# A change to a kernel

A Trainium2 kernel in Tile for eight cores. Each change is traced through the code before it is run; then its result is given, and at the end why.

## The inputs

From the reference program:

~~~python
kernel_name = 'mk_early_fusion_d1_tok_img768_r4_b1e296'
~~~

The reference program's inputs, by name, type and shape, before any split over the cores:

~~~text
x: bfloat16 [16, 64, 64, 3]
txt: bfloat16 [16, 128, 192]
L0_tok_gamma: bfloat16 [3840]
L0_tok_beta: bfloat16 [3840]
L0_tok_W: bfloat16 [3840, 192]
L0_tok_b: bfloat16 [192]
L0_attn_w_attn: bfloat16 [192, 576]
L0_attn_b_attn: bfloat16 [576]
L0_attn_w_proj: bfloat16 [192, 192]
L0_attn_b_proj: bfloat16 [192]
L0_ffn_router_w: bfloat16 [8, 192]
L0_ffn_w1: bfloat16 [8, 192, 768]
L0_ffn_w2: bfloat16 [8, 768, 192]
~~~

## The kernel

This version passes the check below. Parts that the changes do not touch are left out, as marked.

~~~python
from concourse import mybir, bass
from concourse.masks import make_identity
from concourse.replica_groups import PhysicalAddress, get_dma_mask_from_physical, logical_to_physical_core_id
BF = mybir.dt.bfloat16
F32 = mybir.dt.float32
ALU = mybir.AluOpType
ACTF = mybir.ActivationFunctionType
AX = mybir.AxisListType
SH = ("core_a", "core_b", "hbm")
def input_shard_spec():
    return {"x": (SH, None, None, None), "txt": (SH, None, None)}
def kernel(tc, ins, outs):
    nc = tc.nc
    V, A, G, PE, SP = nc.vector, nc.scalar, nc.gpsimd, nc.tensor, nc.sync
    x, txt = ins["x"], ins["txt"]
    out = outs[0]
    with (
        tc.sbuf_pool(name="const", bufs=1) as cp,
        tc.sbuf_pool(name="wt", bufs=1) as wp,
        tc.sbuf_pool(name="work", bufs=1) as sp,
        tc.sbuf_pool(name="small", bufs=4) as sm,
        tc.psum_pool(name="ps", bufs=1) as pp,
    ):
        def psum(tag, shape, bufs, dt=F32):
            return pp.tile(shape, dt, name=tag, tag=tag, bufs=bufs)
        FRONT = tc.manual_schedule(engines={mybir.EngineType.PE, mybir.EngineType.DVE, mybir.EngineType.Activation, mybir.EngineType.Pool, mybir.EngineType.SP})
        FRONT.__enter__()
        T = sp.tile([32, 18, 54], BF, name="T")
        Wt = wp.tile([128, 2, 15, 192], BF, name="Wt")
# ... lines 30 to 41 left out
        G.dma_start(out=T[4:32, 0, 3:51], in_=xr[0:7, 15].rearrange("a (j f) -> a j f", j=4))
        G.dma_start(out=T[0:28, 17, 3:51], in_=xr[1:8, 0].rearrange("a (j f) -> a j f", j=4))
        idf = cp.tile([128, 128], F32, name="idf")
        make_identity(nc, idf[:])
        gT = cp.tile([128, 2, 15], BF, name="gT")
        bT = cp.tile([128, 2, 15], BF, name="bT")
        G.dma_start(out=gT[:], in_=ins["L0_tok_gamma"].rearrange("(h p s) -> p h s", h=2, p=128))
        G.dma_start(out=bT[:], in_=ins["L0_tok_beta"].rearrange("(h p s) -> p h s", h=2, p=128))
        ht = sp.tile([128, 2, 192], BF, name="ht")
        SP.dma_start(out=ht[:].rearrange("p i d -> p (i d)"), in_=txt.rearrange("b (q i) d -> (b q) (i d)", i=2))
        SP.dma_start(out=Wt[:, 0, 8:15], in_=Wv[:, 0, 8:15])
        wz = cp.tile([128, 512], BF, name="wz")
        V.memset(wz[:], 0.0)
        pTs = [psum("S", [128, 2, 512], 2) for _ in range(2)]
        def warm(cols, pw=None):
            if pw is None:
                pw = psum("m", [128, 512], 2)
            while cols > 0:
                n = min(cols, 512)
                PE.matmul(out=pw[:, 0:n], lhsT=wz[:, 0:128], rhs=wz[:, 0:n], start=True, stop=True)
                cols -= n
        pw0 = psum("O", [128, 512], 1)
        warm(512 * 10, pw0)
        wa = wp.tile([128, 576], BF, name="wa")
        wb = wp.tile([65, 576], BF, name="wb")
        tokb = cp.tile([1, 192], BF, name="tokb")
# ... lines 68 to 73 left out
        wpj = wp.tile([128, 3, 192], BF, name="wpj")
        rw = cp.tile([8, 192], BF, name="rw")
        w1a = wp.tile([128, 8, 768], BF, name="w1a")
        w1b = wp.tile([128, 8, 384], BF, name="w1b")
        w2 = wp.tile([128, 8, 6, 192], BF, name="w2")
        V.memset(wpj[:], 0.0)
        cw = cp.tile([32, 18, 18, 3], BF, name="cw")
        V.memset(cw[:], 1.0)
        V.memset(cw[:, 1:17, 1:17, :], 4.0)
        eps = cp.tile([128, 3], F32, name="eps")
# ... lines 84 to 86 left out
        xB = sp.tile([65, 2, 160], BF, name="xB")
        V.memset(xB[64:65], 1.0)
        xiB = sp.tile([65, 4, 32], BF, name="xiB")
        V.memset(xiB[64:65], 1.0)
        ones1 = cp.tile([1, 32], BF, name="ones1")
# ... lines 92 to 94 left out
        idb = cp.tile([128, 128], BF, name="idb")
        V.tensor_copy(out=idb[:], in_=idf[:])
        seam = cp.tile([32, 2], F32, name="seam")
        for u in range(2):
            V.tensor_reduce(out=seam[:, u : u + 1], in_=idf[0:32, 0:32].rearrange("p (b i j) -> p b i j", b=2, i=4)[:, :, 1 - u : 4 - u, :], axis=AX.XYZ, op=ALU.add)
        Tn = sp.tile([32, 3, 18, 48], BF, name="Tn")
        V.tensor_copy(out=Tn[:, 1, 1:17], in_=T[:, 1:17, 3:51])
        V.tensor_copy(out=Tn[:, 0, 1:17], in_=T[:, 1:17, 0:48])
        A.copy(out=Tn[:, 2, 1:17], in_=T[:, 1:17, 6:54])
        for u in range(2):
            V.tensor_scalar(out=T[:, 17 * u], in0=T[:, 17 * u], scalar1=seam[:, u : u + 1], scalar2=None, op0=ALU.mult)
        V.tensor_copy(out=Tn[:, 1, 0:18:17], in_=T[:, 0:18:17, 3:51])
        Tw = sp.tile([32, 972], F32, name="Tw")
        Tq = sp.tile([32, 972], F32, name="Tq")
        s1 = sm.tile([32, 1], F32, name="s1")
        s2 = sm.tile([32, 1], F32, name="s2")
        Tf = T[:].rearrange("p a b -> p (a b)")
        G.tensor_tensor(out=Tw[:], in0=Tf, in1=cw[:].rearrange("p a b c -> p (a b c)"), op=ALU.mult)
        gb = cp.tile([128, 30, 2, 16], BF, name="gb")
        G.tensor_copy(out=gb[:, :, 0], in_=gT[:].rearrange("p h s -> p (h s)").unsqueeze(2).to_broadcast([128, 30, 16]))
        G.tensor_copy(out=gb[:, :, 1], in_=bT[:].rearrange("p h s -> p (h s)").unsqueeze(2).to_broadcast([128, 30, 16]))
        DYX = [(1, 1), (1, 0), (1, 2), (0, 1), (2, 1)]
        ORD = [0, 1, 2, 3, 4]
# ... lines 118 to 124 left out
        def norm_stats(h, P, mv):
            st = sm.tile([128, 6], F32, name="st")
            V.bn_stats(out=st[:P], in_=h)
            V.bn_aggr(out=mv, in_=st[:P])
        def rstd(rs, var, P, k):
            ln = sm.tile([128, 3], F32, name="ln")
            n = var.shape[1]
            A.activation(out=ln[:P, 0:n], in_=var, func=ACTF.Ln, bias=eps[:P, k : k + 1])
            A.activation(out=rs, in_=ln[:P, 0:n], func=ACTF.Exp, scale=-0.5)
        def normed(o, h, mean, rs):
            V.tensor_scalar(out=o, in0=h, scalar1=mean, scalar2=rs, op0=ALU.subtract, op1=ALU.mult)
        xA = sp.tile([128, 2, 160], BF, name="xA")
        mvt = sm.tile([128, 2, 2], F32, name="mvt")
        rst_ = sm.tile([128, 2], F32, name="rst_")
# ... lines 139 to 141 left out
        tokT = sp.tile([128, 2, 15, 32], BF, name="tokT")
        def tok_evac(h):
            V.tensor_tensor(out=tokT[:, h], in0=pTs[h][:, 0].bitcast(BF)[:, 0:480].rearrange("p (k t) -> p k t", k=15), in1=gT[:, h, :].unsqueeze(2).to_broadcast([128, 15, 32]), op=ALU.mult)
        pbt = psum("Z", [128, 512], 1)
        def tok_const(h):
            for n in range(15 * h, 15 * h + 15):
                j = n % 4
                PE.matmul(out=pbt[32 * j : 32 * j + 32, 0:192], lhsT=gb[:, n].rearrange("p a b -> p (a b)"), rhs=Wt[:, h, n % 15], start=n < 4, stop=n >= 26, tile_position=(0, 32 * j))
        def tok_mm(h):
            for n in range(15 * h, 15 * h + 15):
                j = n % 4
                PE.matmul(out=pk[32 * j : 32 * j + 32, 0:192], lhsT=tokT[:, h, n % 15], rhs=Wt[:, h, n % 15], start=n < 4, stop=n >= 26, tile_position=(0, 32 * j))
        tok_evac(0)
        xns = []
        for i in range(2):
            xn = sm.tile([128, 192], BF, name="xn")
# ... lines 158 to 160 left out
        S4 = cp.tile([128, 32], BF, name="S4")
# ... lines 162 to 166 left out
        wqa = wp.tile([128, 2, 12, 2, 16], BF, name="wqa")
        wqb = wp.tile([65, 2, 12, 2, 16], BF, name="wqb")
# ... lines 169 to 178 left out
        qT = sp.tile([128, 3, 288], BF, name="qT")
        kT = sp.tile([128, 3, 256], BF, name="kT")
        def qk(pq, t, g, rhsA, rhsB):
            PE.matmul(out=pq, lhsT=wqa[:, t, 4 * g : 4 * g + 4].rearrange("p h u d -> p (h u d)"), rhs=rhsA, start=True, stop=False)
            PE.matmul(out=pq, lhsT=wqb[:, t, 4 * g : 4 * g + 4].rearrange("p h u d -> p (h u d)"), rhs=rhsB, start=False, stop=True)
        def text_qk(g, t, e=None):
            pq = psum("m", [128, 512], 2)
            qk(pq[:, 0:256], t, g, xA[:, :, 0:128], xB[:, :, 0:128])
            dst = (qT, kT)[t][:, g, 0:256]
            A.copy(out=dst, in_=pq[:, 0:256])
        junk = sp.tile([32, 972], BF, name="junk")
        A.activation(out=junk[:], in_=Tw[:], func=ACTF.Identity, scale=-1.0 / 3840.0, accum_out=s1[:])
# ... lines 191 to 193 left out
        V.scalar_tensor_tensor(out=Tq[:], in0=Tw[:], scalar=-1.0 / 3840.0, in1=Tf, op0=ALU.mult, op1=ALU.mult, accum_out=s2[:])
        tok_const(1)
        betw = sp.tile([128, 192], BF, name="betw")
        A.copy(out=betw[:], in_=pbt[:, 0:192])
        def text_v(b):
            pv = psum("m", [128, 512], 2)
            PE.matmul(out=pv[:, 0:192], lhsT=xA[:, b, 0:128], rhs=wa[:, 384:576], start=True, stop=False)
            PE.matmul(out=pv[:, 0:192], lhsT=xB[:, b, 0:128], rhs=wb[:, 384:576], start=False, stop=True)
            return pv
        def v_evac(b, pv):
            V.tensor_copy(out=vt[:, b, :, 0:16], in_=pv[:, 0:192].rearrange("p (h d) -> p h d", h=12))
        Pt = sp.tile([128, 2, 4, 3, 128], BF, name="Pt")
# ... lines 206 to 220 left out
        var = sm.tile([32, 1], F32, name="var")
        V.scalar_tensor_tensor(out=var[:], in0=s1[:], scalar=s1[:], in1=s2[:], op0=ALU.mult, op1=ALU.add)
        V.tensor_scalar(out=var[:], in0=var[:], scalar1=-1.0, scalar2=0.0, op0=ALU.mult, op1=ALU.max)
        rsx = sm.tile([32, 1], F32, name="rsx")
        tok_mm(1)
        tokp = sp.tile([128, 192], BF, name="tokp")
        A.copy(out=tokp[:], in_=pk[:, 0:192])
        lnx = sm.tile([32, 1], F32, name="lnx")
        A.activation(out=lnx[:], in_=var[:], func=ACTF.Ln, bias=eps[:32, 1:2])
        pc = psum("Z", [128, 512], 1)
        PE.matmul(out=pc[0:32, 0:192], lhsT=S4[:, 0:1].to_broadcast([128, 32]), rhs=betw[:], start=True, stop=True)
        PE.matmul(out=pc[0:32, 192:384], lhsT=S4[:, 16:17].to_broadcast([128, 32]), rhs=betw[:], start=True, stop=False)
        PE.matmul(out=pc[0:32, 192:384], lhsT=ones1[:], rhs=tokb[:], start=False, stop=True)
        gbs = sp.tile([32, 384], F32, name="gbs")
        A.copy(out=gbs[:], in_=pc[0:32, 0:384])
        pi = psum("O", [128, 512], 1)
        PE.matmul(out=pi[0:32, 0:192], lhsT=S4[:], rhs=tokp[:], start=True, stop=True)
        A.activation(out=rsx[:], in_=lnx[:], func=ACTF.Exp, scale=-0.5)
# ... lines 239 to 242 left out
        hx = sp.tile([32, 192], F32, name="hx")
        V.scalar_tensor_tensor(out=hx[:], in0=gbs[:, 0:192], scalar=s1[:], in1=pi[0:32, 0:192], op0=ALU.mult, op1=ALU.add)
        hi = sp.tile([32, 192], F32, name="hi")
        V.scalar_tensor_tensor(out=hi[:], in0=hx[:], scalar=rsx[:], in1=gbs[:, 192:384], op0=ALU.mult, op1=ALU.add)
        text_qk(2, 0)
        text_qk(2, 1)
        mvi = sm.tile([32, 2], F32, name="mvi")
        rsi = sm.tile([32, 1], F32, name="rsi")
# ... lines 251 to 266 left out
        hi2 = sp.tile([128, 2, 192], BF, name="hi2")
        G.memset(hi2[32:64], 0.0)
        G.memset(hi2[64:128], 0.0)
        vt = sp.tile([128, 2, 12, 32], BF, name="vt")
        G.memset(vt[:, :, :, 16:32], 1.0)
        on32 = cp.tile([128, 128], BF, name="on32")
        G.memset(on32[:], 1.0)
        onbd = cp.tile([128, 4, 32], BF, name="onbd")
        vbd = sp.tile([128, 3, 4, 32], BF, name="vbd")
        kbd = sp.tile([128, 3, 4, 32], BF, name="kbd")
        qbd = sp.tile([128, 3, 4, 32], BF, name="qbd")
        imgb = cp.tile([128, 2], F32, name="imgb")
        V.tensor_reduce(out=imgb[:], in_=idf[:].rearrange("p (j b m) -> p b j m", j=4, b=2), axis=AX.XY, op=ALU.add)
        V.tensor_scalar(out=imgb[:], in0=imgb[:], scalar1=1e6, scalar2=-1000010.0, op0=ALU.mult, op1=ALU.add)
        bm = cp.tile([128, 2, 4], F32, name="bm")
        V.tensor_reduce(out=bm[:, 0], in_=idf[:].rearrange("p (j m) -> p j m", j=4), axis=AX.X, op=ALU.add)
        V.tensor_reduce(out=bm[:, 1], in_=idf[:].rearrange("p (j m) -> p j m", j=4)[:, :, 0:16], axis=AX.X, op=ALU.add)
        G.tensor_copy(out=onbd[:], in_=bm[:, 0].unsqueeze(2).to_broadcast([128, 4, 32]))
        G.tensor_copy(out=vbd[:, :, :, 16:32], in_=bm[:, 0].unsqueeze(1).unsqueeze(3).to_broadcast([128, 3, 4, 16]))
        xni = sm.tile([32, 192], BF, name="xni")
        normed(xni[:], hi[:], mvi[:, 0:1], rsi[:])
# ... lines 288 to 296 left out
        xiA = sp.tile([128, 4, 32], BF, name="xiA")
        rwA = cp.tile([128, 8], BF, name="rwA")
        rwB = cp.tile([128, 8], BF, name="rwB")
        G.memset(rwB[0:64], 0.0)
        pt = psum("Z", [128, 2, 128], 1, BF)
        PE.transpose(out=pt[:, 0, 0:32], in_=xni[:, 0:128], identity=idb[0:32, 0:32])
        PE.transpose(out=pt[0:64, 1, 0:32], in_=xni[:, 128:192], identity=idb[0:32, 0:32])
        V.tensor_copy(out=xiA[:], in_=pt[:, 0, 0:32].unsqueeze(1).to_broadcast([128, 4, 32]))
        V.tensor_copy(out=xiB[0:64], in_=pt[0:64, 1, 0:32].unsqueeze(1).to_broadcast([64, 4, 32]))
        v_evac(1, pvs[1])
        warm(256, pwO)
        text_s(1, 0)
        pqi = psum("O", [128, 512], 1)
        for t in (1, 0):
            for g in range(3):
                o = 96 * t + 32 * g
                qk(pqi[:, o : o + 32], t, g, xiA[:, 0], xiB[:, 0])
        V.tensor_tensor(out=qbd[:], in0=pqi[:, 0:96].rearrange("p (g s) -> p g s", g=3).unsqueeze(2).to_broadcast([128, 3, 4, 32]), in1=bm[:, 1].unsqueeze(1).unsqueeze(3).to_broadcast([128, 3, 4, 32]), op=ALU.mult)
        V.tensor_tensor(out=kbd[:], in0=pqi[:, 96:192].rearrange("p (g s) -> p g s", g=3).unsqueeze(2).to_broadcast([128, 3, 4, 32]), in1=bm[:, 1].unsqueeze(1).unsqueeze(3).to_broadcast([128, 3, 4, 32]), op=ALU.mult)
        V.tensor_copy(out=qT[:, :, 256:288], in_=pqi[:, 0:96].rearrange("p (g s) -> p g s", g=3))
        pvi = psum("Z", [128, 512], 1)
        PE.matmul(out=pvi[:, 0:192], lhsT=xiA[:].rearrange("p j t -> p (j t)"), rhs=wa[:, 384:576], start=True, stop=False)
        PE.matmul(out=pvi[:, 0:192], lhsT=xiB[:].rearrange("p j t -> p (j t)"), rhs=wb[:, 384:576], start=False, stop=True)
        V.tensor_tensor(out=vbd[:, :, :, 0:16], in0=pvi[:, 0:192].rearrange("p (g j d) -> p g j d", g=3, j=4), in1=bm[:, 0].unsqueeze(1).unsqueeze(3).to_broadcast([128, 3, 4, 16]), op=ALU.mult)
        text_s(1, 1)
        warm(384)
        pOs, pZs = [None] * 2, [None] * 2
        def text_pv(b):
            pOs[b] = pO = psum("S", [128, 2, 512], 2)[:, 0]
            for g in range(3):
                for j in range(4):
                    PE.matmul(out=pO[32 * j : 32 * j + 32, 128 * g : 128 * g + 128], lhsT=vt[:, b, 4 * g + j], rhs=Pt[:, b, j, g], start=g == 0, stop=False, tile_position=(0, 32 * j))
        def text_z(b):
            pZs[b] = pZ = psum("Zm"[b], [128, 512], 1 + b)
            for j in range(4):
                PE.matmul(out=pZ[32 * j : 32 * j + 32, 0:384], lhsT=on32[:, 0:32], rhs=Pt[:, b, j].rearrange("p g s -> p (g s)"), start=True, stop=False, tile_position=(0, 32 * j))
        Pq = sp.tile([128, 2, 3, 4, 16], BF, name="Pq")
        Pi = sp.tile([128, 2, 432], BF, name="Pi")
        psq = psum("m", [128, 512], 2)
        for b in range(2):
            for g in range(3):
                o = 192 * b + 64 * g
                PE.matmul(out=psq[:, o : o + 64], lhsT=kT[:, g, b * 128 : b * 128 + 128], rhs=qbd[:, g, :, 16 * b : 16 * b + 16], start=True, stop=True)
        text_pv(0)
        psis = []
        for b in range(2):
            psi = psum("mO"[b], [128, 512], 2 - b)
            psis.append(psi)
            for g in range(3):
                PE.matmul(out=psi[:, 128 * g : 128 * g + 128], lhsT=kbd[:, g].rearrange("p j s -> p (j s)"), rhs=qT[:, g, b * 128 : b * 128 + 128], start=True, stop=True)
            for g in range(3):
                PE.matmul(out=psi[:, 384 + 16 * g : 400 + 16 * g], lhsT=kbd[:, g].rearrange("p j s -> p (j s)"), rhs=qT[:, g, 256 + 16 * b : 272 + 16 * b], start=True, stop=True)
        A.activation(out=Pq[:].rearrange("p b g j t -> p (b g j t)"), in_=psq[:, 0:384], func=ACTF.Exp, scale=0.25, bias=eps[:, 2:3])
        for b in range(2):
            A.activation(out=Pi[:, b], in_=psis[b][:, 0:432], func=ACTF.Exp, scale=0.25, bias=imgb[:, b : b + 1])
        aTt = sp.tile([128, 3, 2, 2, 64], BF, name="aTt")
        aTp = sp.tile([128, 3, 128], BF, name="aTi")
        G.memset(aTp[:, :, 32:128], 0.0)
        aTi = aTp[:, :, 0:32].rearrange("p g (u b t) -> p b g t u", u=2, b=2)
        perm = cp.tile([128, 128], BF, name="perm")
        G.memset(perm[:, 32:128], 0.0)
        G.tensor_copy(out=perm[:, 0:32].rearrange("p (u m) -> p m u", u=2), in_=idb[:, 0:32].rearrange("p (m u) -> p m u", u=2))
        text_z(0)
        text_pv(1)
        text_z(1)
        for b in range(2):
            for j in range(4):
                PE.matmul(out=pZs[b][32 * j : 32 * j + 32, 384:432], lhsT=on32[:, 0:32], rhs=Pq[:, b, :, j], start=False, stop=False, tile_position=(0, 32 * j))
            PE.matmul(out=pZs[b][:, 0:432], lhsT=onbd[:].rearrange("p j s -> p (j s)"), rhs=Pi[:, b], start=False, stop=True)
        for b in range(2):
            for g in range(3):
                for j in range(4):
                    PE.matmul(out=pOs[b][32 * j : 32 * j + 32, 384 + 16 * g : 400 + 16 * g], lhsT=vt[:, b, 4 * g + j], rhs=Pq[:, b, g, j], start=False, stop=False, tile_position=(0, 32 * j))
        lzs = sp.tile([128, 2, 432], F32, name="lz")
        rzs = sp.tile([128, 2, 432], F32, name="rz")
        for b in range(2):
            A.activation(out=lzs[:, b], in_=pZs[b][:, 0:432], func=ACTF.Ln)
        ptr = psum("Z", [128, 2, 128], 1, BF)
        PE.transpose(out=ptr[:, 0, 0:8], in_=rw[:, 0:128], identity=idb[0:8, 0:8])
        PE.transpose(out=ptr[:, 1, 0:8], in_=rw[:, 64:192], identity=idb[0:8, 0:8])
        V.tensor_copy(out=rwA[:], in_=ptr[:, 0, 0:8])
        V.tensor_copy(out=rwB[64:128], in_=ptr[64:128, 1, 0:8])
        for b in range(2):
            for g in range(3):
                PE.matmul(out=pOs[b][:, 128 * g : 128 * g + 128], lhsT=vbd[:, g].rearrange("p j s -> p (j s)"), rhs=Pi[:, b, 128 * g : 128 * g + 128], start=False, stop=False)
            for g in range(3):
                PE.matmul(out=pOs[b][:, 384 + 16 * g : 400 + 16 * g], lhsT=vbd[:, g].rearrange("p j s -> p (j s)"), rhs=Pi[:, b, 384 + 16 * g : 400 + 16 * g], start=False, stop=g == 2)
        for b in range(2):
            A.activation(out=rzs[:, b], in_=lzs[:, b], func=ACTF.Exp, scale=-1.0)
        for b in range(2):
            pO, rz = pOs[b], rzs[:, b]
            V.tensor_tensor(out=aTt[:, :, :, b, :].rearrange("p g i q -> p (g i) q"), in0=pO[:, 0:384].rearrange("p (g q) -> p g q", q=64), in1=rz[:, 0:384].rearrange("p (g q) -> p g q", q=64), op=ALU.mult)
        for b in range(2):
            pO, rz = pOs[b], rzs[:, b]
            V.tensor_tensor(out=aTi[:, b], in0=pO[:, 384:432].rearrange("p (g t u) -> p g t u", g=3, u=2), in1=rz[:, 384:432].rearrange("p (g t u) -> p g t u", g=3, u=2), op=ALU.mult)
        h2t = sp.tile([128, 2, 192], F32, name="h2t")
        h2i = sp.tile([32, 192], F32, name="h2i")
        x2 = sp.tile([128, 3, 256], BF, name="x2")
        G.tensor_copy(out=hi2[0:32, 0], in_=hi[:])
        G.tensor_tensor(out=hi2[0:32, 1], in0=hi[:], in1=hi2[0:32, 0], op=ALU.subtract)
        G.memset(x2[:, 2], 0.0)
        x2A = sp.tile([128, 384], BF, name="x2A")
        x2B = sp.tile([128, 384], BF, name="x2B")
        mv2 = sm.tile([128, 3, 2], F32, name="mv2")
        G.memset(x2A[:, 288:384], 0.0)
        G.memset(x2B[:, 288:384], 0.0)
        G.memset(mv2[:], 1.0)
        ut = cp.tile([128, 128], BF, name="ut")
        G.memset(ut[:], 1.0)
        G.affine_select(out=ut[:], in_=ut[:], compare_op=ALU.is_gt, fill=0.0, base=0, pattern=[[1, 128]], channel_multiplier=-1)
        slot = cp.tile([128, 128], BF, name="slot")
        sloti = cp.tile([128, 128], mybir.dt.int32, name="sloti")
        G.iota(sloti[:], pattern=[[1, 128]], base=-256, channel_multiplier=0)
        G.tensor_copy(out=slot[:], in_=sloti[:])
        ps_ = sp.tile([128, 3, 8], F32, name="pos")
        G.memset(ps_[:, 2], 1.0)
        TOK = [(0, 128), (1, 128), (2, 32)]
        hps = [psum("m", [128, 512], 2)[:, 0:192], psum("m", [128, 512], 2)[:, 0:192], psum("O", [128, 512], 1)[:, 0:192]]
        for i in range(2):
            PE.matmul(out=hps[i], lhsT=idb[:], rhs=ht[:, i], start=True, stop=False)
            PE.matmul(out=hps[2], lhsT=perm[:], rhs=hi2[:, i], start=i == 0, stop=False)
        warm(512 * 3, psum("Z", [128, 512], 1))
        for i, P in TOK:
            for g in range(3):
                lhs = aTt[:, g, i].rearrange("p b q -> p (b q)") if i < 2 else aTp[:, g]
                PE.matmul(out=hps[i], lhsT=lhs, rhs=wpj[:, g], start=False, stop=g == 2)
        pwS = psum("S", [128, 2, 512], 2)[:, 0]
        warm(512 * 6, pwS)
        rs2 = sm.tile([128, 3], F32, name="rs2")
        sts = [sm.tile([128, 6], F32, name="st2", tag="st2") for _ in range(3)]
        hs = [h2t[:, 0], h2t[:, 1], h2i[:]]
        for part in (TOK[0:2], TOK[2:3]):
            for i, P in part:
                V.bn_stats(out=sts[i][:P], in_=hps[i][0:P])
            for i, P in part:
                V.bn_aggr(out=mv2[:P, i], in_=sts[i][:P])
            i, P = part[-1]
            rstd(rs2[0:P, part[0][0] : i + 1], mv2[0:P, part[0][0] : i + 1, 1], P, 0)
        nb2 = sm.tile([128, 1], F32, name="nb2")
        V.scalar_tensor_tensor(out=nb2[:], in0=mv2[:, 1, 0:1], scalar=-1.0, in1=rs2[:, 1:2], op0=ALU.mult, op1=ALU.mult)
        A.activation(out=x2[:, 1, 0:192], in_=hps[1], func=ACTF.Identity, scale=rs2[:, 1:2], bias=nb2[:])
        for i, P in (TOK[0], TOK[2]):
            normed(x2[0:P, i, 0:192], hps[i][0:P], mv2[0:P, i, 0:1], rs2[0:P, i : i + 1])
        for i, P in TOK:
            A.copy(out=hs[i], in_=hps[i][0:P])
        for i in range(3):
            P = TOK[i][1]
# ... lines 444 to 446 left out
        for i in range(3):
            PE.transpose(out=ptA[:, i], in_=x2[:, i, 0:128], identity=idb[:])
            PE.transpose(out=ptB[:, i], in_=x2[:, i, 64:192], identity=idb[:])
        V.tensor_copy(out=x2A[:, 0:288], in_=ptA[:].rearrange("p i t -> p (i t)")[:, 0:288])
        V.tensor_copy(out=x2B[:, 0:288], in_=ptB[:].rearrange("p i t -> p (i t)")[:, 0:288])
        warm(512, pwS)
        pl = psum("O", [128, 512], 1)
        for i in range(3):
            PE.matmul(out=pl[:, 8 * i : 8 * i + 8], lhsT=x2A[:, i * 128 : i * 128 + 128], rhs=rwA[:], start=True, stop=False)
            PE.matmul(out=pl[:, 8 * i : 8 * i + 8], lhsT=x2B[:, i * 128 : i * 128 + 128], rhs=rwB[:], start=False, stop=True)
        warm(512 * 2, pwS)
        lg = pl[:, 0:24].rearrange("p (i e) -> p i e", i=3)
        mx = sp.tile([128, 3, 8], F32, name="mx")
        for i in range(3):
            V.max(out=mx[:, i], in_=lg[:, i])
        mk = sp.tile([128, 3, 8], BF, name="mk")
        V.tensor_tensor(out=mk[:], in0=lg, in1=mx[:, :, 1:2].to_broadcast([128, 3, 8]), op=ALU.is_ge)
        ld = sp.tile([128, 3, 8], F32, name="ld")
        V.tensor_tensor(out=ld[:], in0=lg, in1=mx[:, :, 0:1].to_broadcast([128, 3, 8]), op=ALU.subtract)
        pp_ = psum("Z", [128, 512], 1)
        for i in range(3):
            for i2 in range(i):
                PE.matmul(out=pp_[:, 8 * i : 8 * i + 8], lhsT=on32[:], rhs=mk[:, i2], start=i2 == 0, stop=False)
            PE.matmul(out=pp_[:, 8 * i : 8 * i + 8], lhsT=ut[:], rhs=mk[:, i], start=i == 0, stop=True)
        warm(512, pwS)
        ex = sp.tile([128, 3, 8], F32, name="ex")
        A.activation(out=ex[:], in_=ld[:], func=ACTF.Exp)
        den = sp.tile([128, 3], F32, name="den")
        gate = sp.tile([128, 3, 8], F32, name="gate")
        gd = sp.tile([1, 1], F32, name="gd")
        A.activation(out=gd[:], in_=ex[0:1, 0, 0:1], func=ACTF.Gelu_apprx_tanh)
        V.scalar_tensor_tensor(out=ps_[:, 0:2], in0=mk[:, 0:2], scalar=-256.0, in1=pp_[:, 0:16].rearrange("p (i e) -> p i e", i=2), op0=ALU.mult, op1=ALU.add)
        V.scalar_tensor_tensor(out=ps_[0:32, 2], in0=mk[0:32, 2], scalar=-256.0, in1=pp_[0:32, 16:24], op0=ALU.mult, op1=ALU.add)
        FRONT.__exit__(None, None, None)
        oa = psum("O", [128, 512], 1)
        ob = psum("Z", [128, 512], 1)
        every = sp.tile([128, 8, 384], BF, name="every")
        everi = sp.tile([16, 8, 2, 192], BF, name="everi")
        st_ = [dict() for _ in range(8)]
        pr_ = [dict() for _ in range(4)]
        def onehot(e):
            k, u = e // 2, e % 2
            if u == 0:
                pr_[k]["Gm"] = sp.tile([128, 3, 2, 128], BF, name="Gm", tag="Gm", bufs=3)
            for i in range(3):
                V.tensor_scalar(out=pr_[k]["Gm"][:, i, u], in0=slot[:], scalar1=ps_[:, i, e : e + 1], scalar2=None, op0=ALU.is_equal)
        def gated(e, eng=V):
            st_[e]["Gg"] = Gg = sp.tile([128, 3, 128], BF, name="Gg", tag="Gg", bufs=7)
            for i in range(3):
                eng.tensor_scalar(out=Gg[:, i], in0=slot[:], scalar1=ps_[:, i, e : e + 1], scalar2=gate[:, i, e : e + 1], op0=ALU.is_equal, op1=ALU.mult)
        def scat_mat(e, ps):
            pst = ps.bitcast(BF)
            for i in range(3):
                PE.transpose(out=pst[:, 128 * i : 128 * i + 128], in_=st_[e]["Gg"][:, i], identity=idb[:])
        def scat_evac(e, ps, eng):
            st_[e]["St"] = St = sp.tile([128, 384], BF, name="St", tag="St", bufs=4)
            eng(out=St[:], in_=ps.bitcast(BF))
        def gather(k):
            Gm = pr_[k]["Gm"]
            pr_[k]["xg"] = xg = sp.tile([128, 2, 2, 128], BF, name="xg", tag="xg", bufs=2)
            for us in ((0, 1), (1, 2)) if k == 0 else ((0, 2),):
                us = slice(*us)
                px = psum("m", [128, 2, 2, 128], 2)
                for c in range(2):
                    for i in range(3):
                        PE.matmul(out=px[:, c, us], lhsT=x2[:, i, 128 * c : 128 * c + 128], rhs=Gm[:, i, us], start=i == 0, stop=i == 2)
                if k == 0:
                    A.copy(out=xg[:, :, us], in_=px[:, :, us])
                else:
                    V.tensor_copy(out=xg[:, :, us], in_=px[:, :, us])
        def up(k):
            xg = pr_[k]["xg"]
            p1s = [psum("S", [128, 2, 512], 2) for _ in range(2)]
            def wide(e2, first):
                e, p1 = 2 * k + e2, p1s[e2]
                for i in range(3):
                    for u in range(2):
                        f = 384 * u + 128 * i
                        PE.matmul(out=p1[:, u, 128 * i : 128 * i + 128], lhsT=w1a[:, e, f : f + 128], rhs=xg[:, 0, e2], start=first and i == 0, stop=not first and i == 2)
            def narrow(e2, first):
                e, p1 = 2 * k + e2, p1s[e2]
                for i in range(3):
                    for u in range(2):
                        r = slice(64 * u, 64 * u + 64)
                        PE.matmul(out=p1[:, u, 128 * i : 128 * i + 128], lhsT=w1b[r, e, 128 * i : 128 * i + 128], rhs=xg[r, 1, e2], start=first and i == 0, stop=not first and i == 2, tile_position=(64 * u, 0))
            for n, part in enumerate((wide, narrow) if k == 0 else (narrow, wide)):
                for e2 in range(2):
                    part(e2, n == 0)
                    if n == 1:
                        st_[2 * k + e2]["gl"] = gl = sp.tile([128, 2, 384], BF, name="gl", tag="gl", bufs=3)
                        A.activation(out=gl[:], in_=p1s[e2][:, :, 0:384], func=ACTF.Gelu_apprx_tanh)
        def down(e):
            gl = st_[e]["gl"]
            py = psum("m", [128, 512], 2)
            if e < 6:
                scat_mat(e, py[:, 192:384])
            if e == 6:
                count_ok(py[:, 384:385])
            for k in range(6):
                PE.matmul(out=py[:, 0:192], lhsT=gl[:, k // 3, 128 * (k % 3) : 128 * (k % 3) + 128], rhs=w2[:, e, k], start=k == 0, stop=k == 5)
            st_[e]["ys"] = ys = sp.tile([128, 192], BF, name="ys", tag="ys", bufs=4)
            V.tensor_copy(out=ys[:], in_=py[:, 0:192])
            if e == 6:
                flag_in(py[0:1, 384:385])
            if e < 6:
                scat_evac(e, py[:, 192:384], A.copy)
        def scatter(e):
            St, ys = st_[e]["St"], st_[e]["ys"]
            for i in range(2):
                PE.matmul(out=oa[:, 192 * i : 192 * i + 192], lhsT=St[:, 128 * i : 128 * i + 128], rhs=ys[:], start=e == 0 and i == 0, stop=e == 7 and i == 1)
            PE.matmul(out=ob[:, 0:192], lhsT=St[:, 256:384], rhs=ys[:], start=e == 0, stop=e == 7)
        ok1 = sm.tile([128, 1], F32, name="ok1")
        ok2 = sm.tile([128, 1], BF, name="ok2")
        ov = sp.tile([128, 24], F32, name="ov")
        ova = sm.tile([128, 1], F32, name="ova")
        lzm = sm.tile([128, 2], F32, name="lzm")
        flag = sm.tile([1, 1], mybir.dt.int32, name="flag")
        def judge(b):
            V.tensor_reduce(out=lzm[:, b : b + 1], in_=lzs[:, b], axis=AX.X, op=ALU.max, apply_absolute_value=True)
        def judge1():
            psf = ps_[:].rearrange("p i e -> p (i e)")
            V.tensor_scalar(out=ov[:], in0=psf, scalar1=-128.0, scalar2=None, op0=ALU.is_ge)
            V.scalar_tensor_tensor(out=ov[:], in0=psf, scalar=0.0, in1=ov[:], op0=ALU.is_lt, op1=ALU.mult, accum_out=ova[:])
        def judge2():
            G.tensor_scalar(out=ok1[:], in0=lzm[:, 0:1], scalar1=lzm[:, 1:2], scalar2=40.0, op0=ALU.max, op1=ALU.is_lt)
            G.tensor_scalar(out=ova[:], in0=ova[:], scalar1=0.5, scalar2=128.0, op0=ALU.is_lt, op1=ALU.add)
            G.tensor_tensor(out=ok2[:], in0=ova[:], in1=ok1[:], op=ALU.mult)
        def count_ok(pf):
            PE.matmul(out=pf, lhsT=ok2[:].to_broadcast([128, 128]), rhs=on32[:, 0:1], start=True, stop=True)
        def flag_in(pf):
            V.tensor_copy(out=flag[:], in_=pf)
        with tc.manual_schedule(engines={mybir.EngineType.PE, mybir.EngineType.DVE, mybir.EngineType.Activation, mybir.EngineType.Pool}):
            onehot(0)
            onehot(1)
            gather(0)
            V.tensor_reduce(out=den[:], in_=ex[:], axis=AX.X, op=ALU.add)
            V.reciprocal(out=den[:], in_=den[:])
            V.tensor_tensor(out=gate[:], in0=ex[:], in1=den[:].unsqueeze(2).to_broadcast([128, 3, 8]), op=ALU.mult)
            for e in range(2, 4):
                onehot(e)
            for e in (1, 6, 7):
                gated(e, G)
            G.memset(every[:], 0.0)
            G.memset(everi[:], 0.0)
            for k in range(4):
                a, b = 2 * k, 2 * k + 1
                up(k)
                if k < 3:
                    gated(a)
                if 0 < k < 3:
                    gated(b)
                if k < 3:
                    gather(k + 1)
                if k == 3:
                    psS = psum("m", [128, 512], 2)
                    scat_mat(a, psS[:, 0:192])
                    scat_mat(b, psS[:, 192:384])
                    scat_evac(a, psS[:, 0:192], V.tensor_copy)
                    scat_evac(b, psS[:, 192:384], V.tensor_copy)
                if k > 0:
                    scatter(a - 2)
                    if k < 3:
                        scatter(a - 1)
                down(a)
                if k < 2:
                    onehot(a + 4)
                if k == 2:
                    judge(0)
                    judge1()
                down(b)
                if k < 2:
                    onehot(b + 4)
                if k == 2:
                    judge(1)
                    judge2()
            for e in (5, 6, 7):
                scatter(e)
            sound = nc.values_load(flag[0:1, 0:1], engines=[mybir.EngineType.PE, mybir.EngineType.Activation, mybir.EngineType.DVE], min_val=0, max_val=128 * 129)
        mine = sp.tile([128, 384], BF, name="mine")
        minei = sp.tile([32, 192], BF, name="minei")
        V.tensor_tensor(out=mine[:], in0=oa[:, 0:384], in1=h2t[:].rearrange("p i d -> p (i d)"), op=ALU.add)
        V.tensor_tensor(out=minei[:], in0=ob[0:32, 0:192], in1=h2i[:], op=ALU.add)
        def slow_attention():
            for b in range(2):
                for g in range(3):
                    kx = sp.tile([128, 4, 128], BF, name="kx", tag="kx", bufs=1)
                    V.tensor_tensor(out=kx[:], in0=kT[:, g, 128 * b : 128 * b + 128].unsqueeze(1).to_broadcast([128, 4, 128]), in1=bm[:, 1].unsqueeze(2).to_broadcast([128, 4, 128]), op=ALU.mult)
                    own = slice(16 * b, 16 * b + 16)
                    for q0, P, dst in ((128 * b, 128, aTt[:, g, :, b, :]), (256 + 16 * b, 16, aTi[:, b, g])):
                        sc = psum("S", [128, 2, 512], 2)
                        PE.matmul(out=sc[0:P, 0], lhsT=qT[:, g, q0 : q0 + P], rhs=kx[:].rearrange("p j s -> p (j s)"), start=True, stop=True)
                        PE.matmul(out=sc[0:P, 1, 0:128], lhsT=qT[:, g, q0 : q0 + P], rhs=kbd[:, g].rearrange("p j s -> p (j s)"), start=True, stop=True)
                        st = sc[0:P, 0].rearrange("p (j s) -> p j s", j=4)
                        si = sc[0:P, 1, 0:128].rearrange("p (j s) -> p j s", j=4)[:, :, own]
                        m2 = sm.tile([128, 2, 4], F32, name="m2", tag="m2", bufs=1)
                        V.tensor_reduce(out=m2[0:P, 0], in_=st, axis=AX.X, op=ALU.max)
                        V.tensor_reduce(out=m2[0:P, 1], in_=si, axis=AX.X, op=ALU.max)
                        V.tensor_tensor(out=m2[0:P, 0], in0=m2[0:P, 0], in1=m2[0:P, 1], op=ALU.max)
                        ds = sp.tile([128, 4, 144], F32, name="ds", tag="ds", bufs=1)
                        V.tensor_tensor(out=ds[0:P, :, 0:128], in0=st, in1=m2[0:P, 0].unsqueeze(2).to_broadcast([P, 4, 128]), op=ALU.subtract)
                        V.tensor_tensor(out=ds[0:P, :, 128:144], in0=si, in1=m2[0:P, 0].unsqueeze(2).to_broadcast([P, 4, 16]), op=ALU.subtract)
                        A.activation(out=ds[0:P], in_=ds[0:P], func=ACTF.Exp, scale=0.25)
                        V.tensor_reduce(out=m2[0:P, 1], in_=ds[0:P], axis=AX.X, op=ALU.add)
                        V.reciprocal(out=m2[0:P, 1], in_=m2[0:P, 1])
                        pr = sp.tile([128, 5, 128], BF, name="pr", tag="pr", bufs=1)
                        pri = pr[0:P, 4].rearrange("p (j s) -> p j s", j=4)
                        V.memset(pr[0:P, 4], 0.0)
                        V.tensor_tensor(out=pr[0:P, 0:4], in0=ds[0:P, :, 0:128], in1=m2[0:P, 1].unsqueeze(2).to_broadcast([P, 4, 128]), op=ALU.mult)
                        V.tensor_tensor(out=pri[:, :, own], in0=ds[0:P, :, 128:144], in1=m2[0:P, 1].unsqueeze(2).to_broadcast([P, 4, 16]), op=ALU.mult)
                        pp5 = psum("m", [128, 5, 128], 2, BF)
                        for k in range(5):
                            PE.transpose(out=pp5[:, k, 0:P], in_=pr[0:P, k], identity=idb[0:P, 0:P])
                        prT = sp.tile([128, 5, 128], BF, name="prT", tag="prT", bufs=1)
                        A.copy(out=prT[:, :, 0:P], in_=pp5[:, :, 0:P])
                        po = psum("O", [128, 512], 1)
                        PE.matmul(out=po[0:P, 0:128], lhsT=prT[:, 4, 0:P], rhs=vbd[:, g].rearrange("p j s -> p (j s)"), start=True, stop=False)
                        for j in range(4):
                            PE.matmul(out=po[0:P, 32 * j : 32 * j + 32], lhsT=prT[:, j, 0:P], rhs=vt[:, b, 4 * g + j], start=False, stop=j == 3)
                        ao = sp.tile([128, 128], BF, name="ao", tag="ao", bufs=1)
                        V.tensor_copy(out=ao[0:P], in_=po[0:P, 0:128])
                        pa = psum("Z", [128, 128], 1, BF)
                        PE.transpose(out=pa[:, 0:P], in_=ao[0:P], identity=idb[0:P, 0:P])
                        V.tensor_copy(out=dst, in_=pa[:, 0:P].rearrange("p (i q) -> p i q", i=2) if P == 128 else pa[:, 0:P].rearrange("p (t u) -> p t u", u=2))
            for i, P in TOK:
                ph = psum("m", [128, 512], 2)
                for g in range(3):
                    lhs = aTt[:, g, i].rearrange("p b q -> p (b q)") if i < 2 else aTp[:, g, 0:P]
                    PE.matmul(out=ph[0:P, 0:192], lhsT=lhs, rhs=wpj[:, g], start=g == 0, stop=g == 2 and i < 2)
                if i < 2:
                    V.tensor_tensor(out=hs[i], in0=ph[0:P, 0:192], in1=ht[:, i], op=ALU.add)
                else:
                    for u in range(2):
                        PE.matmul(out=ph[0:P, 0:192], lhsT=perm[:, 0:P], rhs=hi2[:, u], start=False, stop=u == 1)
                    V.tensor_copy(out=hs[i], in_=ph[0:P, 0:192])
                norm_stats(hs[i], P, mv2[0:P, i])
# ... lines 682 to 684 left out
        def slow_experts():
            x2D = sp.tile([128, 384], BF, name="x2D")
            for c, xt in ((0, x2A), (1, x2D)):
                px = psum("m", [128, 3, 128], 2, BF)
                for i in range(3):
                    PE.transpose(out=px[:, i], in_=x2[:, i, 128 * c : 128 * c + 128], identity=idb[:])
                V.tensor_copy(out=xt[:], in_=px[:].rearrange("p i t -> p (i t)"))
            pl = psum("O", [128, 512], 1)
            for i in range(3):
                tk = slice(128 * i, 128 * i + 128)
                PE.matmul(out=pl[:, 8 * i : 8 * i + 8], lhsT=x2A[:, tk], rhs=rwA[:], start=True, stop=False)
                PE.matmul(out=pl[:, 8 * i : 8 * i + 8], lhsT=x2D[:, tk], rhs=rwB[:], start=False, stop=True)
            lg = pl[:, 0:24].rearrange("p (i e) -> p i e", i=3)
            for i in range(3):
                V.max(out=mx[:, i], in_=lg[:, i])
            V.tensor_tensor(out=mk[:], in0=lg, in1=mx[:, :, 1:2].to_broadcast([128, 3, 8]), op=ALU.is_ge)
            V.tensor_tensor(out=ld[:], in0=lg, in1=mx[:, :, 0:1].to_broadcast([128, 3, 8]), op=ALU.subtract)
            A.activation(out=ex[:], in_=ld[:], func=ACTF.Exp)
            V.tensor_reduce(out=den[:], in_=ex[:], axis=AX.X, op=ALU.add)
            V.reciprocal(out=den[:], in_=den[:])
            V.tensor_tensor(out=gate[:], in0=ex[:], in1=den[:].unsqueeze(2).to_broadcast([128, 3, 8]), op=ALU.mult)
            V.tensor_tensor(out=gate[:], in0=gate[:], in1=mk[:], op=ALU.mult)
            for e in range(8):
                gl = sp.tile([128, 6, 384], BF, name="gls", tag="gls", bufs=2)
                for k in range(6):
                    u, f = k // 3, 128 * (k % 3)
                    r = slice(64 * u, 64 * u + 64)
                    pu = psum("m", [128, 512], 2)
                    PE.matmul(out=pu[:, 0:384], lhsT=w1a[:, e, 128 * k : 128 * k + 128], rhs=x2A[:], start=True, stop=False)
                    PE.matmul(out=pu[:, 0:384], lhsT=w1b[r, e, f : f + 128], rhs=x2D[r], start=False, stop=True, tile_position=(64 * u, 0))
                    A.activation(out=gl[:, k], in_=pu[:, 0:384], func=ACTF.Gelu_apprx_tanh)
                for i, P in TOK:
                    py = psum("S", [128, 2, 512], 2)[:, 0]
                    for k in range(6):
                        PE.matmul(out=py[0:P, 0:192], lhsT=gl[:, k, 128 * i : 128 * i + P], rhs=w2[:, e, k], start=k == 0, stop=k == 5)
                    V.scalar_tensor_tensor(out=hs[i], in0=py[0:P, 0:192], scalar=gate[0:P, i, e : e + 1], in1=hs[i], op0=ALU.mult, op1=ALU.add)
            A.copy(out=mine[:], in_=h2t[:].rearrange("p i d -> p (i d)"))
            A.copy(out=minei[:], in_=h2i[:])
        with tc.If(sound < 128 * 129, preferred_fallthrough_block=False):
            with tc.If(sound < 128 * 128):
                slow_attention()
# ... lines 726 to 728 left out
        A.dma_start(out=out.rearrange("(r b) t d -> r b t d", b=2)[0, :, 16:144].rearrange("b (q i) d -> b q (i d)", i=2), in_=mine[:])
        with tc.collective(replica_groups=[list(range(8))], shared_outs=[every[:], everi[:]], sems=5) as cc:
            halves = [slice(0, 64), slice(64, 128)]
            for arm in tc.SwitchCoreId([mybir.EngineType.Pool]):
                rank = arm.logical % 8
                phys = [logical_to_physical_core_id(arm.logical - rank + r, arm.node_id_4) for r in range(8)]
                to = PhysicalAddress.from_phys(phys[0], node_id=arm.node_id_4)
                masks = [get_dma_mask_from_physical(p, phys[0]) for p in phys]
                parts = [(every[h], mine[h], cc.sems[2 * (rank > 3) + u]) for u, h in enumerate(halves)] + [(everi[:, :, u], minei[16 * u : 16 * u + 16], cc.sems[4]) for u in range(2)]
                for dst, src, sem in parts if rank else parts[2:]:
                    cc.remote_dma(dst[:, rank], src, remote_sem=sem, pid=to.pnc, routing_id=to.rid, dma_engine_mask=masks[rank])
                if rank == 0:
# ... lines 741 to 744 left out
                    cc.wait_inc(cc.sems[4], 2 * sum(n), acquire=[everi[:]])
        for eng, b, r in ((SP, 0, slice(1, 4)), (SP, 1, slice(1, 4)), (G, 0, slice(4, 8)), (SP, 1, slice(4, 8))):
            eng.dma_start(out=ot[b, :, r], in_=every[64 * b : 64 * b + 64, r])
        for b in range(2):
            (A if b else SP).dma_start(out=oi[b], in_=everi[8 * b : 8 * b + 8].rearrange("p r u d -> p r (u d)"))
~~~

## The check

Each version is built for the chip and then run in the instruction-level simulator with its race detector on. The run must end, and the outputs must be finite and agree with the reference within bounds. A version can fail by a data race, a semaphore race, a deadlock, NaN or inf, wrong values, a read of memory that it has not written, or a refusal by the build. The simulator fills memory that was never written with NaN and refuses most reads of bytes that still belong to an earlier tile. Tile gives a tile its slot at its first write; tiles of one tag take their slots in the order in which the code first writes them, while other ready work may be reordered; a deadlock over slots is found when the kernel is built. The race detector takes semaphore waits and drains, with what follows from them, as order. Queue order serves between TensorE's matmuls and transposes, except in the row-tile case below; on another engine it does not order a compute instruction's write after an earlier compute instruction's read, whatever the distance. It also counts as data races, when nothing orders them, two engines on one PSUM bank and 32-partition quadrant, reads included; two matmuls from different row tiles of one tiling mode into one bank and quadrant; and two Pool instructions in which different Q7 cores both read or both write the same 16 partitions, the cores being counted from each operand's start partition. A wait on an engine's compute instruction covers its earlier compute instructions. Most reads of SBUF or PSUM bytes last written under another tensor's name are refused, padding included.

## Change 1, to the kernel above

~~~diff
--- before.py
+++ after.py
@@ -410,6 +410,17 @@
         G.tensor_copy(out=slot[:], in_=sloti[:])
         ps_ = sp.tile([128, 3, 8], F32, name="pos")
         G.memset(ps_[:, 2], 1.0)
+        sel = cp.tile([128, 8, 128], BF, name="sel")
+        selc = cp.tile([128, 8], F32, name="selc")
+        G.tensor_tensor(out=selc[:], in0=idf[:, 0:8], in1=idf[:, 8:16], op=ALU.add)
+        G.tensor_copy(out=sel[:], in_=selc[:].unsqueeze(2).to_broadcast([128, 8, 128]))
+        slbi = cp.tile([128, 1], mybir.dt.int32, name="slbi")
+        G.iota(slbi[:], pattern=[[0, 1]], base=256, channel_multiplier=-1)
+        slb = cp.tile([128, 1], F32, name="slb")
+        G.tensor_copy(out=slb[:], in_=slbi[:])
+        pg = sp.tile([128, 3, 128], BF, name="pg")
+        G.memset(pg[:], 0.0)
+        pgT = sp.tile([128, 288], BF, name="pgT")
         TOK = [(0, 128), (1, 128), (2, 32)]
         hps = [psum("m", [128, 512], 2)[:, 0:192], psum("m", [128, 512], 2)[:, 0:192], psum("O", [128, 512], 1)[:, 0:192]]
         for i in range(2):
@@ -490,17 +501,28 @@
                 pr_[k]["Gm"] = sp.tile([128, 3, 2, 128], BF, name="Gm", tag="Gm", bufs=3)
             for i in range(3):
                 V.tensor_scalar(out=pr_[k]["Gm"][:, i, u], in0=slot[:], scalar1=ps_[:, i, e : e + 1], scalar2=None, op0=ALU.is_equal)
-        def gated(e, eng=V):
-            st_[e]["Gg"] = Gg = sp.tile([128, 3, 128], BF, name="Gg", tag="Gg", bufs=7)
+        def gates():
+            V.tensor_scalar(out=pg[:, :, 8:16], in0=gate[:], scalar1=0.5, scalar2=None, op0=ALU.mult)
+            V.tensor_copy(out=pg[:, :, 0:8], in_=ps_[:])
+        def gates_T():
+            pt = psum("m", [128, 3, 128], 2, BF)
             for i in range(3):
-                eng.tensor_scalar(out=Gg[:, i], in0=slot[:], scalar1=ps_[:, i, e : e + 1], scalar2=gate[:, i, e : e + 1], op0=ALU.is_equal, op1=ALU.mult)
+                PE.transpose(out=pt[:, i], in_=pg[:, i], identity=idb[:])
+            V.tensor_copy(out=pgT[:, 0:32], in_=pt[:, 2, 0:32])
+            V.tensor_copy(out=pgT[:, 32:288], in_=pt[:, 0:2].rearrange("p i t -> p (i t)"))
         def scat_mat(e, ps):
-            pst = ps.bitcast(BF)
-            for i in range(3):
-                PE.transpose(out=pst[:, 128 * i : 128 * i + 128], in_=st_[e]["Gg"][:, i], identity=idb[:])
-        def scat_evac(e, ps, eng):
-            st_[e]["St"] = St = sp.tile([128, 384], BF, name="St", tag="St", bufs=4)
-            eng(out=St[:], in_=ps.bitcast(BF))
+            PE.matmul(out=ps, lhsT=sel[:, e], rhs=pgT[:], start=True, stop=True)
+        def scat_evac(e, ps, on_act):
+            wd = sp.tile([128, 288], BF, name="wd", tag="wd", bufs=3)
+            if on_act:
+                A.activation(out=wd[:], in_=ps, func=ACTF.Relu, bias=slb[:])
+            else:
+                V.tensor_scalar(out=wd[:], in0=ps, scalar1=slb[:], scalar2=0.0, op0=ALU.add, op1=ALU.max)
+            st_[e]["wd"] = wd
+        def scat_finish(e):
+            st_[e]["St"] = St = sp.tile([128, 288], BF, name="St", tag="St", bufs=4)
+            wd = st_[e]["wd"]
+            V.scalar_tensor_tensor(out=St[:], in0=wd[:], scalar=0.75, in1=wd[:], op0=ALU.is_lt, op1=ALU.mult)
         def gather(k):
             Gm = pr_[k]["Gm"]
             pr_[k]["xg"] = xg = sp.tile([128, 2, 2, 128], BF, name="xg", tag="xg", bufs=2)
@@ -539,22 +561,22 @@
             gl = st_[e]["gl"]
             py = psum("m", [128, 512], 2)
             if e < 6:
-                scat_mat(e, py[:, 192:384])
+                scat_mat(e, py[:, 192:480])
             if e == 6:
                 count_ok(py[:, 384:385])
             for k in range(6):
                 PE.matmul(out=py[:, 0:192], lhsT=gl[:, k // 3, 128 * (k % 3) : 128 * (k % 3) + 128], rhs=w2[:, e, k], start=k == 0, stop=k == 5)
             st_[e]["ys"] = ys = sp.tile([128, 192], BF, name="ys", tag="ys", bufs=4)
-            V.tensor_copy(out=ys[:], in_=py[:, 0:192])
+            V.tensor_scalar(out=ys[:], in0=py[:, 0:192], scalar1=2.0, scalar2=None, op0=ALU.mult)
             if e == 6:
                 flag_in(py[0:1, 384:385])
             if e < 6:
-                scat_evac(e, py[:, 192:384], A.copy)
+                scat_evac(e, py[:, 192:480], True)
         def scatter(e):
             St, ys = st_[e]["St"], st_[e]["ys"]
             for i in range(2):
-                PE.matmul(out=oa[:, 192 * i : 192 * i + 192], lhsT=St[:, 128 * i : 128 * i + 128], rhs=ys[:], start=e == 0 and i == 0, stop=e == 7 and i == 1)
-            PE.matmul(out=ob[:, 0:192], lhsT=St[:, 256:384], rhs=ys[:], start=e == 0, stop=e == 7)
+                PE.matmul(out=oa[:, 192 * i : 192 * i + 192], lhsT=St[:, 32 + 128 * i : 160 + 128 * i], rhs=ys[:], start=e == 0 and i == 0, stop=e == 7 and i == 1)
+            PE.matmul(out=ob[:, 0:192], lhsT=St[:, 0:128], rhs=ys[:], start=e == 0, stop=e == 7)
         ok1 = sm.tile([128, 1], F32, name="ok1")
         ok2 = sm.tile([128, 1], BF, name="ok2")
         ov = sp.tile([128, 24], F32, name="ov")
@@ -584,25 +606,23 @@
             V.tensor_tensor(out=gate[:], in0=ex[:], in1=den[:].unsqueeze(2).to_broadcast([128, 3, 8]), op=ALU.mult)
             for e in range(2, 4):
                 onehot(e)
-            for e in (1, 6, 7):
-                gated(e, G)
+            gates()
             G.memset(every[:], 0.0)
             G.memset(everi[:], 0.0)
             for k in range(4):
                 a, b = 2 * k, 2 * k + 1
                 up(k)
-                if k < 3:
-                    gated(a)
-                if 0 < k < 3:
-                    gated(b)
+                if k == 0:
+                    gates_T()
                 if k < 3:
                     gather(k + 1)
                 if k == 3:
-                    psS = psum("m", [128, 512], 2)
-                    scat_mat(a, psS[:, 0:192])
-                    scat_mat(b, psS[:, 192:384])
-                    scat_evac(a, psS[:, 0:192], V.tensor_copy)
-                    scat_evac(b, psS[:, 192:384], V.tensor_copy)
+                    for e in (a, b):
+                        ps = psum("m", [128, 512], 2)[:, 0:288]
+                        scat_mat(e, ps)
+                        scat_evac(e, ps, False)
+                    for e in (a, b):
+                        scat_finish(e)
                 if k > 0:
                     scatter(a - 2)
                     if k < 3:
@@ -616,6 +636,9 @@
                 down(b)
                 if k < 2:
                     onehot(b + 4)
+                if k < 3:
+                    scat_finish(a)
+                    scat_finish(b)
                 if k == 2:
                     judge(1)
                     judge2()
~~~

### Trace

1. Diff, in order.
- FRONT tail: Pool builds `selc`, `sel` [128,8,128] bf16, `slbi`, `slb`, zeroed `pg` [128,3,128]; declares `pgT` [128,288].
- `gated` and its `Gg` tag (7 slots) go. `gates`, `gates_T` (tag "m", bf16), new `scat_mat` (one matmul), `scat_evac` (tag `wd`, 3 slots) and `scat_finish` (`St`, 288 wide, 4 slots) come in.
- `down`: scatter columns 192:480 of `py`; `ys` is doubled.
- `scatter`: new `St` slices.
- Main loop: `gates()`, `gates_T()` at k=0, two "m" tiles at k=3, `scat_finish` after `down(b)`.

2. Pool setup. `selc[:] = idf[:, 0:8] + idf[:, 8:16]` is 1 at p=e and p=8+e. `sel` repeats this over 128 columns; a zero-step read is legal. `idf` was filled by `make_identity` under the same name. `G.iota(... base=256, channel_multiplier=-1)` gives 256-p, copied to fp32. All operands are SBUF starting at partition 0, so core k owns the same 16 partitions in each; the Trainium skill's warning about Pool instructions crossing cores does not bite.

3. Are all the bytes of `pg` and `pgT` written? `G.memset(pg[:], 0.0)` covers everything; `gates` then overwrites columns 8:16 with gate/2 and 0:8 with `ps_`. `ps_[:, 2]` was set to 1.0 and rows 0:32 replaced; blocks 0 and 1 are full. `gate` covers 128x3x8, and its padding rows derive from zeroed columns of `x2A`/`x2B`, so logits there are 0 and finite. Transposes fill `pt[:, 0..2]` over 128 partitions. `pgT[:, 0:32]` and `[:, 32:288]` tile the whole width. Rows 16 to 127 are zeros. No unwritten byte reaches the matmul.

4. Does the arithmetic reproduce the gated one-hot? The matmul gives pos + gate/2 for expert e in every output partition m, with K=128 and sel's two ones. `ps_` is -256*mk + count, and `slot` runs -256 to -129.
- Selected, count c: the value after `slb` is c-m+gate/2. At c=m it is gate/2, at most 0.5. At c=m-1 it is at most -0.5, clipped to 0. At c=m+1 it is at least 1.
- Unselected: pos >= 0, so the value is at least 256-127 = 129.
- `is_lt 0.75` times `wd` leaves exactly gate/2 at c=m; everything else becomes 0. `ys` times 2 restores the factor.

5. Does bf16 break the positions? Integers from -256 to -129 fit 8 significant bits, so they are exact. Unselected counts between 257 and 288 may round by one, far above 0.75. An overflowed selected count c>=128 gives at least 1 for every m, hence 0 as before. Gate/2 beside 256 in fp32 loses about 2^-16 absolute, below bf16 rounding for all but the small routed gates; all gates were rounded to bf16 before as well. Values hold.

6. Token order. `pgT` puts block 2 (32 tokens) first, then blocks 0 and 1. `scatter` i=0 reads `St[:, 32:160]`, i=1 reads `160:288`, and `ob` reads `0:128`. Rows 32 to 127 of `ob` hold other tokens, finite; only `ob[0:32, 0:192]` goes into `minei`. The start/stop flags of `oa` and `ob` are unchanged.

7. PSUM. `py[:, 192:480]` is fp32 columns up to 480 of 512, within one 2 KiB bank; N=288. Its start clears the bank's bits, then k=0 of the down group clears them again; the Trainium skill's PSUM page says only bits go, not data, and the scatter product is already a finished group. e=6 puts `count_ok` at column 384 but has no scatter there, so no overlap. V reads `py[:, 0:192]` and Activation reads `py[:, 192:480]` in the same bank: an ordering is needed, and it is one tile in one bank, where Tile serializes two engines. The bf16 `pt` has 768 bytes, even contiguous runs, so transpose pairs are aligned words.

8. Tag "m", two slots, in code order: gather(0) writes two `px`; `gates_T` takes the first after its `A.copy`; gather(1) takes the second; down(0) waits for V's two `pgT` copies, down(1) for V's `xg` copy. In V's queue `pgT` copies and gather(1)'s copy precede `ys`(0). Activation's gather(0) copies precede up(0)'s Gelu calls. Middle, k=2: gather(3), down(4), down(5) alternate, each freed by V and Activation work already queued. Last, k=3: ps(6) takes down(4)'s slot, ps(7) down(5)'s; down(6) and down(7) follow V's evacuations. No cycle.

9. `wd` and `St` slots. `wd` e uses slot e mod 3. wd(2) is first use; wd(3) on Activation reuses wd(0), whose reader `scat_finish(0)` sits at the end of k=0 in V. wd(7) on V reuses wd(4), read by `scat_finish(4)` at the end of k=2. Could this same-engine write after read be unordered? PE gives no cover: scatter(4) follows scat_mat(7). The closing fact is the slot: the first write to a reused slot depends on the release of the earlier tile, which depends on all its accessors, V's read included, and Tile emits that wait. `St`(4) needs scatter(0), issued at k=1; `St`(6) and (7) need scatter(2) and (3), issued at k=2 before. `scat_finish(6)` and (7) precede scatter(6), (7). Closed.

10. Do waits removed with `gated` matter? It read `ps_` and `gate` on Pool and V; nobody else leaned on `Gg`. `gates` now reads both on V after `gate` is formed in the same block, as an ordinary tracked dependency. `G.memset(every[:])` follows no new Pool work there.

11. Operand legality. `A.activation(... ACTF.Relu, bias=slb[:])` reads PSUM with a [128,1] fp32 bias; the Trainium skill lists relu as filler in every activation set. V's `tensor_scalar` on PSUM mixes a pointer and an immediate. `scalar_tensor_tensor` reads `wd` twice from partition 0: same quadrant, so no Vector hang. No Pool instruction touches PSUM.

12. Space. Added: sel 2048, pg 768, pgT 576, wd 1728, under 200 for the small ones before padding. Removed: Gg 7*768 = 5376, St 4*192 = 768. The total shrinks.

13. Left-out lines in the tail of the slow paths could only matter if they used `Gg`; the printed parts do not. The riskiest new access is V writing wd(7) over wd(4), closed by the tile release in step 9; next is the shared bank in `down`, closed by same-bank serialization. No fault was met on the printed lines, so the forecast is a pass.

Verdict before the run: it passes the check (chance of passing: 83 in 100).

### Result

The version passed the check.

## Why change 1 passed

A near version read memory that it had not written, or went out of bounds:

~~~text
concourse.bass_interp.WorkerFailure: Worker process crashed during simulation: 1 (exit code 1), 2 (exit code 1), 3 (exit code 1), 4 (exit code 1), 5 (exit code 1), 6 (exit code 1), 7 (exit code 1), 8 (exit code 1)
Worker 1 raised RuntimeError: Attempt to read data for sbuf tensor St_1065 (id: 150) accessed memory that's potentially conflicting with
- St_905 (line 522, id: 131)
(The other workers' errors are in this exception's `raised`, and on stderr.)
~~~

From that version to this one:

~~~diff
--- before.py
+++ after.py
@@ -421,5 +421,5 @@
         pg = sp.tile([128, 3, 128], BF, name="pg")
         G.memset(pg[:], 0.0)
-        pgT = sp.tile([128, 384], BF, name="pgT")
+        pgT = sp.tile([128, 288], BF, name="pgT")
         TOK = [(0, 128), (1, 128), (2, 32)]
         hps = [psum("m", [128, 512], 2)[:, 0:192], psum("m", [128, 512], 2)[:, 0:192], psum("O", [128, 512], 1)[:, 0:192]]
@@ -509,7 +509,8 @@
             for i in range(3):
                 PE.transpose(out=pt[:, i], in_=pg[:, i], identity=idb[:])
-            V.tensor_copy(out=pgT[:], in_=pt[:].rearrange("p i t -> p (i t)"))
+            V.tensor_copy(out=pgT[:, 0:32], in_=pt[:, 2, 0:32])
+            V.tensor_copy(out=pgT[:, 32:288], in_=pt[:, 0:2].rearrange("p i t -> p (i t)"))
         def scat_mat(e, ps):
-            PE.matmul(out=ps, lhsT=sel[:, e], rhs=pgT[:, 0:288], start=True, stop=True)
+            PE.matmul(out=ps, lhsT=sel[:, e], rhs=pgT[:], start=True, stop=True)
         def scat_evac(e, ps, on_act):
             wd = sp.tile([128, 288], BF, name="wd", tag="wd", bufs=3)
@@ -520,9 +521,7 @@
             st_[e]["wd"] = wd
         def scat_finish(e):
-            st_[e]["St"] = St = sp.tile([128, 384], BF, name="St", tag="St", bufs=4)
-            if e < 4:
-                V.memset(St[:, 288:384], 0.0)
+            st_[e]["St"] = St = sp.tile([128, 288], BF, name="St", tag="St", bufs=4)
             wd = st_[e]["wd"]
-            V.scalar_tensor_tensor(out=St[:, 0:288], in0=wd[:], scalar=0.75, in1=wd[:], op0=ALU.is_lt, op1=ALU.mult)
+            V.scalar_tensor_tensor(out=St[:], in0=wd[:], scalar=0.75, in1=wd[:], op0=ALU.is_lt, op1=ALU.mult)
         def gather(k):
             Gm = pr_[k]["Gm"]
@@ -577,6 +576,6 @@
             St, ys = st_[e]["St"], st_[e]["ys"]
             for i in range(2):
-                PE.matmul(out=oa[:, 192 * i : 192 * i + 192], lhsT=St[:, 128 * i : 128 * i + 128], rhs=ys[:], start=e == 0 and i == 0, stop=e == 7 and i == 1)
-            PE.matmul(out=ob[:, 0:192], lhsT=St[:, 256:384], rhs=ys[:], start=e == 0, stop=e == 7)
+                PE.matmul(out=oa[:, 192 * i : 192 * i + 192], lhsT=St[:, 32 + 128 * i : 160 + 128 * i], rhs=ys[:], start=e == 0 and i == 0, stop=e == 7 and i == 1)
+            PE.matmul(out=ob[:, 0:192], lhsT=St[:, 0:128], rhs=ys[:], start=e == 0, stop=e == 7)
         ok1 = sm.tile([128, 1], F32, name="ok1")
         ok2 = sm.tile([128, 1], BF, name="ok2")
~~~

The easiest place to break was the operand that `scatter` feeds to `oa` and `ob`. The last block holds 32 tokens, yet `ob` takes 128 columns of `St`.

The near version made `St` 384 wide. Its `scalar_tensor_tensor` wrote `St[:, 0:288]`, and `V.memset(St[:, 288:384], 0.0)` ran only `if e < 4`. Tiles for e from 4 to 7 reuse the four slots, so they relied on zeros written under earlier tiles' names, while `lhsT=St[:, 256:384]` read those 96 columns. The message names both tiles: a read of `St_1065` met bytes of `St_905`. Likely these are e=4 and e=0; the message gives no e.

The deciding rule is the check's own: most reads of SBUF or PSUM bytes last written under another tensor's name are refused, padding included, and a matmul's `lhsT` is such a read.

Here every tile is 288 wide and `V.scalar_tensor_tensor(out=St[:], ...)` writes all of it. Copying block 2 to `pgT[:, 0:32]` and blocks 0 and 1 to `pgT[:, 32:288]` lets the short block borrow real columns: reads are `0:128`, `32:160` and `160:288`, all inside 288. Columns 32 to 127 give `ob` rows of other tokens, but only `ob[0:32, 0:192]` reaches `minei`.

On a chip. No chip run of this version is shown, and a pass in the simulator leaves that open.

The trace in hindsight. The forecast was right. Step 6 decided most of it with the slices and the unused `ob` rows, and step 3 showed that `pgT` is filled. No step said outright that each reused `St` tile is fully rewritten under its own name before `scatter` reads it; step 9 treated `St` only as slot ordering, and step 13 named `wd` as the riskiest access. Step 5's "counts between 257 and 288" is off by one: `ut` is strict (`is_gt`), so over 288 tokens the count is at most 287; the conclusion stands. The other numbers recount correctly. The pass settles the `wd` reuse and the shared bank in `down` for this run. Step 13 set the unseen slow-path lines aside; they remain unread.

To carry over. When a tile in a rotating tag is only partly written on each use, check that every column later read is written under that same tile's name on every trip, because zeros left by an earlier tile in the slot do not count in this check.
